# A change to a kernel

A Trainium2 kernel in raw Bass. Each change is traced through the code before it is run; then its result is given, and at the end why.

## The inputs

From the reference program:

~~~python
kernel_name = 'mk_adj_resnorm_d1_adj_512_bc9177'
_drawn_inputs = setup_inputs
def setup_inputs(seed: int = 0):
    np.random.seed(seed)
    _w = jnp.asarray
    def _rec_inputs():
        import jax
        import jax.numpy as jnp
        _gk = jax.random.key(seed)
        x = 7.22e-05 + 1 * jax.random.normal(jax.random.fold_in(_gk, 1), (16, 1024, 512), jnp.float32)
        _w = (1.0 + jnp.arange(1024, dtype=jnp.float32)) ** -0.5
        _w = _w / _w.mean()
        _pij = jnp.clip(0.00390625 * _w[:, None] * _w[None, :], 0.0, 1.0)
        _a = jax.random.uniform(jax.random.fold_in(_gk, 2), (16, 1024, 1024)) < _pij
        adj = _a.astype(jnp.int32)
        return x, adj
    x, adj = _rec_inputs()
    def _L0_gnn_setup():
        import jax, jax.numpy as jnp
        import numpy as np
        EMBED_DIM = 512
        N_HEADS = 8
        HEAD_DIM = EMBED_DIM // N_HEADS
        NEG_INF = -1000000000.0
        key = jax.random.key(seed)
        ks = jax.random.split(key, 10)
        bs, n_agents = (64, 256)
        inputs = jax.random.normal(ks[0], (bs, n_agents, EMBED_DIM), dtype=jnp.float32)
        adj = jax.random.randint(ks[1], (bs, n_agents, n_agents), 0, 2, dtype=jnp.int32)
        s = 1.0 / np.sqrt(EMBED_DIM)
        Wq = jax.random.normal(ks[2], (EMBED_DIM, EMBED_DIM), dtype=jnp.float32) * s
        Wk = jax.random.normal(ks[3], (EMBED_DIM, EMBED_DIM), dtype=jnp.float32) * s
        Wv = jax.random.normal(ks[4], (EMBED_DIM, EMBED_DIM), dtype=jnp.float32) * s
        Wo = jax.random.normal(ks[5], (EMBED_DIM, EMBED_DIM), dtype=jnp.float32) * s
        bq = jnp.zeros((EMBED_DIM,), jnp.float32)
        bk = jnp.zeros((EMBED_DIM,), jnp.float32)
        bv = jnp.zeros((EMBED_DIM,), jnp.float32)
        bo = jnp.zeros((EMBED_DIM,), jnp.float32)
        return {'inputs': inputs, 'adj': adj, 'Wq': Wq, 'bq': bq, 'Wk': Wk, 'bk': bk, 'Wv': Wv, 'bv': bv, 'Wo': Wo, 'bo': bo}
    _L0_gnn_all = _L0_gnn_setup()
    _L0_gnn_in = {k: v for k, v in _L0_gnn_all.items() if k in ('Wq', 'bq', 'Wk', 'bk', 'Wv', 'bv', 'Wo', 'bo', )}
    del _L0_gnn_all
    return {
        "x": x,
        "adj": adj,
        "L0_gnn_Wq": _L0_gnn_in["Wq"],
        "L0_gnn_bq": _L0_gnn_in["bq"],
        "L0_gnn_Wk": _L0_gnn_in["Wk"],
        "L0_gnn_bk": _L0_gnn_in["bk"],
        "L0_gnn_Wv": _L0_gnn_in["Wv"],
        "L0_gnn_bv": _L0_gnn_in["bv"],
        "L0_gnn_Wo": _L0_gnn_in["Wo"],
        "L0_gnn_bo": _L0_gnn_in["bo"],
    }
def setup_inputs(seed=0):
    import zlib
    import numpy as np
    out = dict(_drawn_inputs(seed))
    spreads = {'L0_gnn_bq': (0.0, 0.348),
     'L0_gnn_bk': (0.0, 0.8),
     'L0_gnn_bv': (0.0, 0.1),
     'L0_gnn_bo': (0.0, 0.1)}
    factors = {}
    for name, (base, spread) in spreads.items():
        noise = np.random.default_rng([zlib.crc32(name.encode()), seed]).standard_normal(out[name].shape)
        drawn = base * np.exp(spread * noise) if base else spread * noise
        out[name] = jnp.asarray(drawn.astype(out[name].dtype))
    for name, factor in factors.items():
        out[name] = (out[name] * factor).astype(out[name].dtype)
    return out
~~~

## The kernel

This version passes the check below. Parts that the changes do not touch are left out, as marked.

~~~python
import concourse.bass as bass
from concourse import mybir
from contextlib import ExitStack
F32 = mybir.dt.float32
F32R = mybir.dt.float32r
BF16 = mybir.dt.bfloat16
I32 = mybir.dt.int32
ALU = mybir.AluOpType
ACT = mybir.ActivationFunctionType
P = 128
BATCH, N, D = 16, 1024, 512
HEADS = 8
HD = D // HEADS
PAIRS = HEADS // 2
# ... lines 15 to 20 stand in the diff
TERMS = ((0, 0), (0, 1), (1, 0))
QH, QL, KH, KL = 0, 1, 2, 3
def until(engine, sem, r, per, count):
    if not isinstance(r, int):
        engine.wait_ge(sem, r * per + count)
    elif r * per + count > 0:
        engine.wait_ge(sem, r * per + count)
def one(b):
    return slice(b, b + 1) if isinstance(b, int) else bass.ds(b, 1)
def project(nc, xt, wq, bq, wk, bk, wv, bv, qk_all, v_all):
    ROUND = 2
    ROUNDS = BATCH // ROUND
    QK_ITEMS, V_ITEMS = 2 * PAIRS, QT // 2
    PER_HALF = QK_ITEMS + V_ITEMS
    ITEMS = 2 * PER_HALF
    BANKS = 8
    QK_RING, V_RING = 4, 2
    with ExitStack() as ctx:
        def sb(name, shape, dt):
            return ctx.enter_context(nc.sbuf_tensor(name, shape, dt))
        def sem(name):
            return ctx.enter_context(nc.semaphore(name))
        w_raw = sb("w_raw", [P, KD, D], F32)
        w_hi = sb("w_hi", [P, 3, KD, D], F32R)
        w_lo = sb("w_lo", [P, 3, KD, D], F32R)
        bias_qk = sb("bias_qk", [P, 2, PAIRS], F32)
        bias_v = sb("bias_v", [P, D], F32)
        x_raw = sb("x_raw", [P, KD, N], F32)
        xt_hi = sb("xt_hi", [P, 2, KD, N], F32R)
        xt_lo = sb("xt_lo", [P, 2, KD, N], F32R)
        out_qk = sb("out_qk", [P, QK_RING, 2, HALF], F32R)
        out_v = sb("out_v", [P, V_RING, D], F32)
        bank = [ctx.enter_context(nc.psum_tensor(f"bank{n}", [P, HALF], F32)) for n in range(BANKS)]
        w_in = sem("w_in")
        bias_in = sem("bias_in")
        w_hi_done = sem("w_hi_done")
        w_lo_done = sem("w_lo_done")
        x_in = [sem(f"x_raw_in{n}") for n in range(2)]
# ... lines 59 to 64 left out
        v_out = [sem(f"v_out{n}") for n in range(V_RING)]
        block = ctx.enter_context(nc.Block())
        def kind(n):
            half, m = n // PER_HALF, n % PER_HALF
            if m < QK_ITEMS:
                return half, (m // PAIRS, m % PAIRS), None
            return half, None, half * V_ITEMS + m - QK_ITEMS
# ... lines 72 to 75 left out
        def all_batches(engine, batch):
            for par in range(ROUND):
                batch(0, par)
            with engine.Fori(1, ROUNDS) as r:
                for par in range(ROUND):
                    batch(r, par)
        @block.sync
        def _(sp):
            def load_x(r, par):
                b = r * ROUND + par
                for half in range(2):
                    cols = slice(half * HALF, (half + 1) * HALF)
                    until(sp, x_split, r, 2 * ROUND, 2 * par + half - 1)
                    sp.nop(nofuse=True)
                    sp.dma_start(x_raw[:, :, cols],
                                 xt[one(b), :, cols].rearrange("o (k p) n -> p (o k) n", p=P)
                                 ).then_inc(x_in[half], 16)
            def load_w(n, w):
                if n:
                    sp.wait_ge(w_lo_done, n)
                sp.dma_start(w_raw[:, :, :], w.rearrange("(k p) n -> p k n", p=P)).then_inc(w_in, 16)
            def store(r, par, n):
                b = r * ROUND + par
                half, qk, tile = kind(n)
                until(sp, emptied, r, ROUND * ITEMS, par * ITEMS + n + 1)
                sp.nop(nofuse=True)
                if qk:
                    which, pair = qk
                    ring = qk_count(n) % QK_RING
                    sp.dma_start(qk_all[one(b), pair, :, 2 * which:2 * which + 2, half * HALF:(half + 1) * HALF]
# ... lines 106 to 113 stand in the diff
                    with nc.allow_non_contiguous_dma(reason="512 bias values, once"):
                        for n, v in enumerate((bq, bk)):
                            sp.dma_start(bias_qk[:, n, :], v.rearrange("(g p) -> p g", p=P)).then_inc(bias_in, 16)
                    sp.dma_start(bias_v[:, :], bv.rearrange("(a n) -> a n", a=1).to_broadcast([P, D])
                                 ).then_inc(bias_in, 16)
                    for n, w in enumerate((wq, wk, wv)):
                        load_w(n, w)
                for n in range(ITEMS):
                    if n == 1 and par == 0:
                        load_x(r, 1)
                    if n == 1 and par == 1:
                        load_x(r + 1, 0)
                    store(r, par, n)
            for par in range(ROUND):
                batch(0, par)
            with sp.Fori(1, ROUNDS - 1) as r:
                for par in range(ROUND):
                    batch(r, par)
            r = ROUNDS - 1
            for n in range(ITEMS):
                if n == 1:
                    load_x(r, 1)
                store(r, 0, n)
            for n in range(ITEMS):
                store(r, 1, n)
# ... lines 139 to 145 stand in the diff
                terms = [(a, b, k) for a, b in TERMS for k in range(KD)]
                for n, (a, b, k) in enumerate(terms):
                    lhs, rhs = parts(a, b, k)
                    last = nc.tensor.matmul(out, lhs, rhs, start=n == 0, stop=n == len(terms) - 1)
                last.then_inc(filled, 1)
            x, w = (xt_hi, xt_lo), (w_hi, w_lo)
            def batch(r, par):
                for n in range(ITEMS):
                    half, qk, tile = kind(n)
                    if n % PER_HALF == 0:
                        until(pe, x_split, r, 2 * ROUND, 2 * par + half + 1)
                    if r is 0 and par == 0 and half == 0 and n in (0, PAIRS, QK_ITEMS):
                        pe.wait_ge(w_lo_done, 1 + n // PAIRS)
                    until(pe, emptied, r, ROUND * ITEMS, par * ITEMS + n - BANKS + 1)
                    out = bank[n % BANKS][:, :]
                    if qk:
                        which, pair = qk
                        product(out, lambda i, j, k: (w[i][:, which, k, pair * P:(pair + 1) * P],
                                                      x[j][:, par, k, half * HALF:(half + 1) * HALF]))
# ... lines 165 to 168 left out
        def _(act):
            def split_x(r, par, half):
                until(act, x_in[half], r, 16 * ROUND, 16 * (par + 1))
                until(act, filled, r, ROUND * ITEMS, (par - 2) * ITEMS + (half + 1) * PER_HALF)
                cols = slice(half * HALF, (half + 1) * HALF)
                nc.scalar.activation(xt_hi[:, par, :, cols], x_raw[:, :, cols], ACT.Copy).then_inc(x_hi_done, 1)
            def high(r, par, n):
                half, qk, tile = kind(n)
                if not qk:
                    return
                which, pair = qk
                m = qk_count(n)
                until(act, qk_out[m % QK_RING], r, 16 * ROUND * 2 * QK_ITEMS // QK_RING,
                      16 + 16 * ((par * 2 * QK_ITEMS + m) // QK_RING))
                until(act, filled, r, ROUND * ITEMS, par * ITEMS + n + 1)
                nc.scalar.activation(out_qk[:, m % QK_RING, 0, :], bank[n % BANKS][:, :], ACT.Identity,
                                     bias=bias_qk[:, which, pair:pair + 1]).then_inc(high_done, 1)
            def batch(r, par, last=False):
                if r is 0 and par == 0:
                    split_x(0, 0, 0)
                    for n in range(3):
                        act.wait_ge(w_in, 16 * (n + 1))
                        nc.scalar.activation(w_hi[:, n, :, :], w_raw[:, :, :], ACT.Copy).then_inc(w_hi_done, 1)
                        if n == 0:
                            split_x(0, 0, 1)
                    act.wait_ge(bias_in, 48)
                for n in range(ITEMS):
                    high(r, par, n)
                    if n % PER_HALF == 3 and not last:
                        split_x(r if par == 0 else r + 1, 1 - par, n // PER_HALF)
            for par in range(ROUND):
                batch(0, par)
            with act.Fori(1, ROUNDS - 1) as r:
                for par in range(ROUND):
                    batch(r, par)
            batch(ROUNDS - 1, 0)
            batch(ROUNDS - 1, 1, last=True)
        @block.vector
        def _(dve):
# ... lines 208 to 214 stand in the diff
                nc.vector.tensor_tensor(xt_lo[:, par, :, cols], x_raw[:, :, cols],
                                        xt_hi[:, par, :, cols].bitcast(F32), ALU.subtract).then_inc(x_split, 1)
            def empty(r, par, n):
                half, qk, tile = kind(n)
                if qk:
                    which, pair = qk
                    m = qk_count(n)
                    until(dve, high_done, r, ROUND * 2 * QK_ITEMS, par * 2 * QK_ITEMS + m + 1)
                    nc.vector.scalar_tensor_tensor(out=out_qk[:, m % QK_RING, 1, :], in0=bank[n % BANKS][:, :],
                                                   scalar=bias_qk[:, which, pair:pair + 1],
# ... lines 225 to 232 stand in the diff
            def batch(r, par, last=False):
                if r is 0 and par == 0:
                    split_x(0, 0, 0)
                    for n in range(3):
                        dve.wait_ge(w_hi_done, n + 1)
                        nc.vector.tensor_tensor(w_lo[:, n, :, :], w_raw[:, :, :], w_hi[:, n, :, :].bitcast(F32),
                                                ALU.subtract).then_inc(w_lo_done, 1)
                        if n == 0:
                            split_x(0, 0, 1)
                    dve.wait_ge(bias_in, 48)
                for n in range(ITEMS):
                    empty(r, par, n)
                    if n % PER_HALF == 3 and not last:
                        split_x(r if par == 0 else r + 1, 1 - par, n // PER_HALF)
            for par in range(ROUND):
                batch(0, par)
            with dve.Fori(1, ROUNDS - 1) as r:
                for par in range(ROUND):
                    batch(r, par)
            batch(ROUNDS - 1, 0)
# ... lines 253 to 278 stand in the diff
        with engine.Fori(1, LAST) as r:
            for t in range(STEPS):
                slot(r, t)
        for t in range(STEPS + TAIL):
# ... lines 283 to 331 stand in the diff
        masks_made = sem("masks_made")
        scored = sem("scored")
        masked = sem("masked")
# ... lines 335 to 347 stand in the diff
        var_done = sem("var_done")
        std_done = sem("std_done")
        finished = sem("finished")
        z_free = [sem(f"z_free{n}") for n in range(Z_RING)]
        block = ctx.enter_context(nc.Block())
        def rows_of(t, b, q):
# ... lines 354 to 372 stand in the diff
                sp.dma_start(adj_in[:, n % 2, :], rows_of(adj, r + n // QT, n % QT)).then_inc(adj_in_done[n % 2], 16)
            def load_x(r, o):
                until(sp, summed, r, QT, o - 1)
                sp.nop(nofuse=True)
                sp.dma_start(x_res[:, o % 2, :], rows_of(x, r + o // QT, o % QT)).then_inc(x_in[o % 2], 16)
            def store(r, o):
                until(sp, finished, r, QT, o + 1)
# ... lines 380 to 433 stand in the diff
                until(pool, finished, r, QT, o)
                pool.nop(nofuse=True)
                nc.gpsimd.tensor_scalar(var_eps[:, :], mean_var[:, o % Z_RING, 1:2], LN_EPS, None,
                                        ALU.add).then_inc(var_done, 1)
                nc.gpsimd.tensor_scalar(neg_mean[:, :], mean_var[:, o % Z_RING, 0:1], -1.0, None,
                                        ALU.mult).then_inc(var_done, 1)
                until(pool, var_done, r, 2 * QT, 2 * (o + 1))
                nc.gpsimd.tensor_tensor(inv_std[:, :], var_eps[:, :], half_power[:, :], ALU.pow).then_inc(std_done, 1)
                until(pool, std_done, r, QT, o + 1)
# ... lines 443 to 465 stand in the diff
                    for n, (a, b) in enumerate(TERMS):
# ... lines 467 to 529 stand in the diff
                until(act, masked, r, TILES, 2 * t + head + 1)
# ... lines 531 to 632 stand in the diff
        'L0_gnn_Wo', 'L0_gnn_bo']
def kernel(**inputs):
    import numpy as _np
    import concourse.bacc as _bacc
    from concourse import mybir as _mybir
    from concourse.bass_utils import run_bass_kernel_spmd as _run
    inputs = dict(inputs)
    inputs['x_t'] = _np.swapaxes(_np.asarray(inputs['x']), 1, 2)
    nc = _bacc.Bacc("TRN2", target_bir_lowering=False, num_devices=1)
    arrays, args = {}, []
    for name in _INS:
        a = _np.ascontiguousarray(inputs[name])
        arrays[f"in_{name}_dram"] = a
        args.append(nc.dram_tensor(f"in_{name}_dram", a.shape, _mybir.dt.from_np(a.dtype), kind="ExternalInput").ap())
    out = nc.dram_tensor("out_0_dram", (BATCH, N, D), _mybir.dt.float32, kind="ExternalOutput").ap()
# ... lines 648 to 650 left out
~~~

## The check

Each version is built for the chip and then run in the instruction-level simulator with its race detector on. The run must end, and the outputs must be finite and agree with the reference within bounds. A version can fail by a data race, a semaphore race, a deadlock, NaN or inf, wrong values, a read of memory that it has not written, or a refusal by the build. The simulator fills memory that was never written with NaN and refuses most reads of bytes that still belong to an earlier tile.

## Change 1, to the kernel above

~~~diff
--- before.py
+++ after.py
@@ -15,6 +15,9 @@
 KD = D // P
 QT = N // P
 HALF = 512
+BLK = 32
+KB = P // BLK
+FJ = N // BLK
 SCALE = HD ** -0.5
 MASKED = -1e30
 LN_EPS = 1e-5
@@ -106,8 +109,10 @@
                                  .rearrange("o p w n -> p (o w) n"),
                                  out_qk[:, ring, :, :].bitcast(F32)).then_inc(qk_out[ring], 16)
                 else:
-                    sp.dma_start(v_all[one(b), tile * P:(tile + 1) * P, :].rearrange("o p n -> p (o n)"),
-                                 out_v[:, tile % V_RING, :]).then_inc(v_out[tile % V_RING], 16)
+                    for a in range(KB):
+                        sp.dma_start(v_all[one(b), :, :, KB * tile + a, :].rearrange("o g c d -> c (o g) d"),
+                                     out_v[a * BLK:(a + 1) * BLK, tile % V_RING, :].rearrange("c (g d) -> c g d", g=PAIRS)
+                                     ).then_inc(v_out[tile % V_RING], 16)
             def batch(r, par):
                 if isinstance(r, int) and par == 0:
                     load_x(r, 0)
@@ -139,7 +144,7 @@
             for n in range(QK_RING):
                 sp.wait_ge(qk_out[n], 16 + BATCH * 2 * QK_ITEMS // QK_RING * 16)
             for n in range(V_RING):
-                sp.wait_ge(v_out[n], 16 + BATCH * QT // V_RING * 16)
+                sp.wait_ge(v_out[n], KB * 16 + BATCH * QT // V_RING * KB * 16)
         @block.tensor
         def _(pe):
             def product(out, parts):
@@ -208,7 +213,7 @@
             for n in range(QK_RING):
                 dve.nop().then_inc(qk_out[n], 16)
             for n in range(V_RING):
-                dve.nop().then_inc(v_out[n], 16)
+                dve.nop().then_inc(v_out[n], KB * 16)
             def split_x(r, par, half):
                 until(dve, x_hi_done, r, 2 * ROUND, 2 * par + half + 1)
                 cols = slice(half * HALF, (half + 1) * HALF)
@@ -225,8 +230,8 @@
                                                    in1=out_qk[:, m % QK_RING, 0, :].bitcast(F32),
                                                    op0=ALU.add, op1=ALU.subtract).then_inc(emptied, 1)
                 else:
-                    until(dve, v_out[tile % V_RING], r, 16 * ROUND * QT // V_RING,
-                          16 + 16 * ((par * QT + tile) // V_RING))
+                    until(dve, v_out[tile % V_RING], r, KB * 16 * ROUND * QT // V_RING,
+                          KB * 16 + KB * 16 * ((par * QT + tile) // V_RING))
                     until(dve, filled, r, ROUND * ITEMS, par * ITEMS + n + 1)
                     nc.vector.tensor_tensor(out_v[:, tile % V_RING, :], bank[n % BANKS][:, :], bias_v[:, :],
                                             ALU.add).then_inc(emptied, 1)
@@ -253,26 +258,23 @@
             batch(ROUNDS - 1, 1, last=True)
 def attend(nc, x, adj, wo, bo, qk_all, v_all, out):
     FIRST, LAST = 0, BATCH - 1
-    STEPS = PAIRS * QT
+    HALVES = 2
+    T = 4
+    UNITS = HALVES * PAIRS
+    STEPS = UNITS * T
     TILES = 2 * STEPS
-    UNIT = 2
-    PARTS = 4
-    UNITS = STEPS // UNIT
-    PU = QT // UNIT
-    CH = UNIT * P
-    AHEAD = 3
-    TAIL = 16
-    RING = 4
-    Z_RING = 4
-    WO_SLOT = 8
+    CHUNKS = ((0, 11), (11, 22), (22, FJ))
+    NC = len(CHUNKS)
+    AHEAD = 2
+    RING = 2
+    Z_RING = 2
+    TAIL = 26
     def out_slot(o):
-        return o // QT * STEPS + 30 + 11 * (o % QT) // 7
-    def mask_slot(n):
-        return 3 * QT - 1 + n
+        return o // T * (STEPS // HALVES) + 23 + T * (o % T)
     def outs_of(r, t, shift=0):
         return [o for o in range(-QT if r is not FIRST else 0, QT) if out_slot(o) + shift == t]
     def masks_of(r, t, shift=0):
-        return [n for n in range(QT) if mask_slot(n) + shift == t] if r is not LAST else []
+        return [n for n in range(QT if r is not LAST else QT // HALVES) if T * n + 1 + shift == t]
     def rounds(engine, slot):
         for t in range(-AHEAD, STEPS):
             slot(FIRST, t)
@@ -283,49 +285,52 @@
             slot(LAST, t)
     def there(r, n, per):
         return not (r is FIRST and n < 0) and not (r is LAST and n >= per)
+    def q_tile(t):
+        t %= STEPS
+        return t // (T * PAIRS) * T + t % T
     with ExitStack() as ctx:
         def sb(name, shape, dt):
             return ctx.enter_context(nc.sbuf_tensor(name, shape, dt))
-        def pb(name, shape, dt):
-            return ctx.enter_context(nc.psum_tensor(name, shape, dt))
         def sem(name):
             return ctx.enter_context(nc.semaphore(name))
         wo_hi = sb("wo_hi", [P, PAIRS, D], F32R)
         wo_lo = sb("wo_lo", [P, PAIRS, D], F32R)
-        bias_o = sb("bias_o", [P, D], F32)
-        ident = sb("ident", [P, P], F32)
-        qk = sb("qk", [P, 2, 4, N], F32R)
-        v_pair = sb("v_pair", [P, 2, QT, P], F32)
+        bias_pad = sb("bias_pad", [P, D], F32R)
+        ones = sb("ones", [P, P], F32R)
+        q_part = sb("q_part", [P, 2, 2, T * P], F32R)
+        k_part = sb("k_part", [P, 2, 2, N], F32R)
+        v_block = sb("v_block", [P, FJ, P], F32)
         adj_in = sb("adj_in", [P, 2, N], I32)
         mask = sb("mask", [P, QT, N], BF16)
         prob = sb("prob", [P, RING, 2, N], F32)
         neg_max = sb("neg_max", [P, RING, 2], F32)
         row_sum = sb("row_sum", [P, RING, 2], F32)
         row_inv = sb("row_inv", [P, RING, 2], F32)
-        prob_t = sb("prob_t", [P, 2, QT, 2, CH], F32)
-        att_hi = sb("att_hi", [P, PAIRS, N], F32R)
-        att_lo = sb("att_lo", [P, PAIRS, N], F32R)
+        one_col = sb("one_col", [P, 1], F32)
+        prob_t = sb("prob_t", [P, 2, 2, FJ, T, BLK], F32)
+        att = sb("att", [P, HALVES, PAIRS, T * P], F32)
+        att_hi = sb("att_hi", [P, 2, PAIRS, P], F32R)
+        att_lo = sb("att_lo", [P, 2, PAIRS, P], F32R)
         x_res = sb("x_res", [P, 2, D], F32)
         z = sb("z", [P, Z_RING, D], F32)
-        wo_raw = z
         stats = sb("stats", [P, 6], F32)
         mean_var = sb("mean_var", [P, Z_RING, 2], F32)
         half_power = sb("half_power", [P, 1], F32)
         var_eps = sb("var_eps", [P, 1], F32)
         neg_mean = sb("neg_mean", [P, 1], F32)
         inv_std = sb("inv_std", [P, 1], F32)
-        score = [pb(f"score{n}", [P, N], F32) for n in range(2)]
-        turned = [pb(f"turned{n}", [P, HALF], F32) for n in range(2)]
-        mixed = pb("mixed", [P, HALF], F32)
-        outp = pb("outp", [P, HALF], F32)
+        wo_raw = att[:, 0, :, :]
+        bias_raw = att[:, 1, 0, :]
+        score = [ctx.enter_context(nc.psum_tensor(f"score{n}", [P, N], F32)) for n in range(2)]
+        mixed = ctx.enter_context(nc.psum_tensor("mixed", [P, KB, HALF], F32))
+        outp = mixed[:, 0, :]
         wo_in = sem("wo_in")
         bias_in = sem("bias_o_in")
+        consts = sem("consts")
         wo_hi_done = sem("wo_hi_done")
         wo_lo_done = sem("wo_lo_done")
-        ident_zero = sem("ident_zero")
-        ident_done = sem("ident_done")
         qk_in = [sem(f"qk_in{n}") for n in range(2)]
-        v_in = [sem(f"v_in{n}") for n in range(2)]
+        v_in = [sem(f"v_in{n}") for n in range(NC)]
         adj_in_done = [sem(f"adj_in_done{n}") for n in range(2)]
         x_in = [sem(f"x_in{n}") for n in range(2)]
         edges_made = sem("edges_made")
@@ -335,13 +340,13 @@
         exped = sem("exped")
         inverted = sem("inverted")
         normed = sem("normed")
-        transposed = sem("transposed")
-        kept = [sem("kept_low"), sem("kept_high")]
-        mixed_done = sem("mixed_done")
+        turned = sem("turned")
+        part_mixed = sem("part_mixed")
+        att_kept = sem("att_kept")
         att_hi_done = sem("att_hi_done")
-        att_done = sem("att_done")
+        att_lo_done = sem("att_lo_done")
         projected = sem("projected")
-        biased = sem("biased")
+        clipped = sem("clipped")
         summed = sem("summed")
         stat_done = sem("stat_done")
         ready = sem("ready")
@@ -354,19 +359,25 @@
             return t[one(b), q * P:(q + 1) * P, :].rearrange("o p n -> p (o n)")
         @block.sync
         def _(sp):
-            def load_qk(r, g):
-                until(sp, scored, r, STEPS, (g - 1) * QT)
+            def load_qk(r, u):
+                b, half, g = r + u // UNITS, u % UNITS // PAIRS, u % PAIRS
+                until(sp, scored, r, STEPS, (u - 1) * T)
                 sp.nop(nofuse=True)
-                sp.dma_start(qk[:, g % 2, :, :].bitcast(F32),
-                             qk_all[one(r + g // PAIRS), g % PAIRS, :, :, :].rearrange("o p w n -> p (o w) n")
-                             ).then_inc(qk_in[g % 2], 16)
-            def load_v(r, g):
-                until(sp, mixed_done, r, UNITS, (g - 1) * PU)
+                sp.dma_start(q_part[:, u % 2, :, :].bitcast(F32),
+                             qk_all[one(b), g, :, QH:QL + 1, half * T * P:(half + 1) * T * P]
+                             .rearrange("o p w n -> p (o w) n")).then_inc(qk_in[u % 2], 16)
+                sp.dma_start(k_part[:, u % 2, :, :].bitcast(F32),
+                             qk_all[one(b), g, :, KH:KL + 1, :].rearrange("o p w n -> p (o w) n")
+                             ).then_inc(qk_in[u % 2], 16)
+            def load_v(r, u, c):
+                b, g = r + u // UNITS, u % PAIRS
+                lo, hi = CHUNKS[c]
+                until(sp, part_mixed, r, UNITS * NC, (u - 1) * NC + c + 1)
                 sp.nop(nofuse=True)
-                cols = slice(g % PAIRS * P, (g % PAIRS + 1) * P)
-                sp.dma_start(v_pair[:, g % 2, :, :],
-                             v_all[one(r + g // PAIRS), :, cols].rearrange("o (t p) d -> p (o t) d", p=P)
-                             ).then_inc(v_in[g % 2], 16)
+                for i in range(KB):
+                    sp.dma_start(v_block[i * BLK:(i + 1) * BLK, lo:hi, :],
+                                 v_all[one(b), g, :, lo:hi, :].rearrange("o c j d -> c (o j) d")
+                                 ).then_inc(v_in[c], 16)
             def load_adj(r, n):
                 until(sp, masks_made, r, QT, n - 1)
                 sp.nop(nofuse=True)
@@ -380,54 +391,67 @@
                 sp.nop(nofuse=True)
                 sp.dma_start(rows_of(out, r + o // QT, o % QT), z[:, o % Z_RING, :]).then_inc(z_free[o % Z_RING], 16)
             load_qk(FIRST, 0)
-            for n in range(QT):
+            for n in range(T):
                 load_adj(FIRST, n)
-                if n == 3:
-                    load_v(FIRST, 0)
+            for c in range(NC):
+                load_v(FIRST, 0, c)
             load_qk(FIRST, 1)
-            sp.dma_start(wo_raw[:, :, :], wo.rearrange("(g p) n -> p g n", p=P)).then_inc(wo_in, 16)
-            sp.dma_start(bias_o[:, :], bo.rearrange("(a n) -> a n", a=1).to_broadcast([P, D])).then_inc(bias_in, 16)
-            load_v(FIRST, 1)
+            sp.dma_start(wo_raw, wo.rearrange("(g p) n -> p g n", p=P)).then_inc(wo_in, 16)
+            sp.dma_start(bias_raw, bo.rearrange("(a n) -> a n", a=1).to_broadcast([P, D])).then_inc(bias_in, 16)
             def slot(r, t):
-                g = (t + 10) // QT
-                if (t + 10) % QT == 0 and there(r, g, PAIRS) and not (r is FIRST and g < 2):
-                    load_qk(r, g)
-                g = (t + 6) // QT
-                if (t + 6) % QT == 0 and there(r, g, PAIRS) and not (r is FIRST and g < 2):
-                    load_v(r, g)
+                if (t + 6) % T == 0:
+                    u = (t + 6) // T
+                    if there(r, u, UNITS) and not (r is FIRST and u < 2):
+                        load_qk(r, u)
+                if (t - 1) % T < NC:
+                    u, c = (t - 1) // T, (t - 1) % T
+                    if there(r, u, UNITS) and not (r is FIRST and u < 1):
+                        load_v(r, u, c)
                 for n in masks_of(r, t, -3):
-                    load_adj(r, QT + n)
-                for o in outs_of(r, t, -3):
+                    load_adj(r, T + n)
+                for o in outs_of(r, t, -2):
                     load_x(r, o)
-                for o in outs_of(r, t, 3):
+                for o in outs_of(r, t, 6):
                     store(r, o)
             rounds(sp, slot)
             for n in range(Z_RING):
                 sp.wait_ge(z_free[n], 16 + BATCH * QT // Z_RING * 16)
         @block.gpsimd
         def _(pool):
-            nc.gpsimd.memset(ident[:, :], 0.0).then_inc(ident_zero, 1)
-            pool.wait_ge(ident_zero, 1)
-            nc.gpsimd.affine_select(out=ident[:, :], in_=ident[:, :], compare_op=ALU.not_equal, fill=1.0,
-                                    base=0, pattern=[[-1, P]], channel_multiplier=1).then_inc(ident_done, 1)
-            nc.gpsimd.memset(half_power[:, :], -0.5).then_inc(ident_done, 1)
+            nc.gpsimd.memset(bias_pad[:, :].bitcast(F32), 0.0).then_inc(consts, 1)
+            nc.gpsimd.memset(ones[:, :].bitcast(F32), 1.0).then_inc(consts, 1)
+            nc.gpsimd.memset(half_power[:, :], -0.5).then_inc(consts, 1)
+            nc.gpsimd.memset(one_col[:, :], 1.0).then_inc(consts, 1)
             def make_mask(r, n):
-                until(pool, adj_in_done[n % 2], r, QT // 2 * 16, QT // 2 * 16 + (n // 2 + 1) * 16)
-                until(pool, masked, r, TILES, 2 * ((PAIRS - 1) * QT + n + 1))
+                until(pool, adj_in_done[n % 2], r, QT // 2 * 16, (T + n) // 2 * 16 + 16)
+                until(pool, masked, r, TILES, TILES // HALVES * (n // T))
                 pool.nop(nofuse=True)
-                nc.gpsimd.tensor_scalar(mask[:, n, :], adj_in[:, n % 2, :], 1.0, 0.0, ALU.min, ALU.max
-                                        ).then_inc(edges_made, 1)
+                m = mask[:, (T + n) % QT, :]
+                nc.gpsimd.tensor_scalar(m, adj_in[:, n % 2, :], 1.0, 0.0, ALU.min, ALU.max).then_inc(edges_made, 1)
                 until(pool, edges_made, r, QT, n + 1)
                 pool.nop(nofuse=True)
-                nc.gpsimd.tensor_scalar(mask[:, n, :], mask[:, n, :], -MASKED, MASKED, ALU.mult, ALU.add
-                                        ).then_inc(masks_made, 1)
+                nc.gpsimd.tensor_scalar(m, m, -MASKED, MASKED, ALU.mult, ALU.add).then_inc(masks_made, 1)
             def normalise(r, t, head):
-                if head == 0:
-                    until(pool, inverted, r, STEPS, t + 1)
-                    pool.nop(nofuse=True)
+                inv = row_inv[:, t % RING, head:head + 1]
+                until(pool, exped, r, TILES, 2 * t + head + 1)
+                pool.nop(nofuse=True)
+                nc.gpsimd.tensor_tensor(inv, one_col[:, :], row_sum[:, t % RING, head:head + 1], ALU.divide
+                                        ).then_inc(inverted, 1)
+                until(pool, inverted, r, TILES, 2 * t + head + 1)
+                pool.nop(nofuse=True)
                 part = prob[:, t % RING, head, :]
-                nc.gpsimd.tensor_scalar(part, part, row_inv[:, t % RING, head:head + 1], 1.0,
-                                        ALU.mult, ALU.mult).then_inc(normed, 1)
+                nc.gpsimd.tensor_scalar(part, part, inv, 1.0, ALU.mult, ALU.mult).then_inc(normed, 1)
+            def split_low(r, o):
+                until(pool, att_hi_done, r, QT, o + 1)
+                q = o % QT
+                nc.gpsimd.tensor_tensor(att_lo[:, o % 2, :, :], att[:, q // T, :, q % T * P:(q % T + 1) * P],
+                                        att_hi[:, o % 2, :, :].bitcast(F32), ALU.subtract).then_inc(att_lo_done, 1)
+            def add_x(r, o):
+                zo = z[:, o % Z_RING, :]
+                until(pool, clipped, r, QT, o + 1)
+                until(pool, x_in[o % 2], r, QT // 2 * 16, (o // 2 + 1) * 16)
+                pool.nop(nofuse=True)
+                nc.gpsimd.tensor_tensor(zo, zo, x_res[:, o % 2, :], ALU.add).then_inc(summed, 1)
             def finish(r, o):
                 zo = z[:, o % Z_RING, :]
                 until(pool, ready, r, QT, o + 1)
@@ -443,23 +467,26 @@
                 pool.nop(nofuse=True)
                 nc.gpsimd.tensor_scalar(zo, zo, neg_mean[:, :], inv_std[:, :], ALU.add, ALU.mult
                                         ).then_inc(finished, 1)
-            pool.wait_ge(ident_done, 2)
+            pool.wait_ge(consts, 4)
             def slot(r, t):
-                if there(r, t + AHEAD - 2, STEPS):
+                if there(r, t + 1, STEPS):
                     for head in range(2):
-                        normalise(r, t + AHEAD - 2, head)
+                        normalise(r, t + 1, head)
+                for o in outs_of(r, t, -1):
+                    split_low(r, o)
                 for o in outs_of(r, t, 1):
+                    add_x(r, o)
+                for o in outs_of(r, t, 4):
                     finish(r, o)
                 for n in masks_of(r, t):
                     make_mask(r, n)
             rounds(pool, slot)
         @block.tensor
         def _(pe):
-            pe.wait_ge(ident_done, 2)
             def scores(r, t):
-                g, q = t // QT, t % QT
-                if q == 0:
-                    until(pe, qk_in[g % 2], r, PAIRS // 2 * 16, (g // 2 + 1) * 16)
+                u = t // T
+                if t % T == 0:
+                    until(pe, qk_in[u % 2], r, UNITS // 2 * 32, (u // 2 + 1) * 32)
                 until(pe, masked, r, TILES, 2 * t)
                 for half in range(2):
                     cols = slice(half * HALF, (half + 1) * HALF)
@@ -467,63 +494,48 @@
                         for head in range(2):
                             rows = slice(head * HD, (head + 1) * HD)
                             last = nc.tensor.matmul(score[head][:, cols],
-                                                    qk[rows, g % 2, QH + a, q * P:(q + 1) * P],
-                                                    qk[rows, g % 2, KH + b, cols],
+                                                    q_part[rows, u % 2, a, t % T * P:(t % T + 1) * P],
+                                                    k_part[rows, u % 2, b, cols],
                                                     start=n == 0, stop=n == len(TERMS) - 1)
                 last.then_inc(scored, 1)
-            def turn(r, t, head):
-                m = 2 * t + head
-                until(pe, normed, r, TILES, m + 1)
-                for half in range(2):
-                    until(pe, kept[half], r, TILES, m)
-                    for n in range(4):
-                        k = half * 4 + n
-                        last = nc.tensor.transpose(turned[half][:, n * P:(n + 1) * P],
-                                                   prob[:, t % RING, head, k * P:(k + 1) * P], ident[:, :])
-                    last.then_inc(transposed, 1)
-            def mix(r, u, part):
-                g = u // PU
-                if part == 0:
-                    if u % PU == 0:
-                        until(pe, v_in[g % 2], r, PAIRS // 2 * 16, (g // 2 + 1) * 16)
-                    for half in range(2):
-                        until(pe, kept[half], r, TILES, (u + 1) * 2 * UNIT)
-                    until(pe, att_done, r, UNITS, u)
-                for k in range(QT // PARTS * part, QT // PARTS * (part + 1)):
-                    for head in range(2):
-                        rows = slice(head * HD, (head + 1) * HD)
-                        last = nc.tensor.matmul(mixed[rows, 0:CH], v_pair[:, g % 2, k, rows],
-                                                prob_t[:, u % 2, k, head, :], start=k == 0, stop=k == QT - 1)
-                if part == PARTS - 1:
-                    last.then_inc(mixed_done, 1)
+            def mix(r, u, c):
+                until(pe, v_in[c], r, UNITS * KB * 16, (u + 1) * KB * 16)
+                if c == 0:
+                    until(pe, turned, r, TILES, (u + 1) * 2 * T)
+                    until(pe, att_kept, r, UNITS, u)
+                for j in range(*CHUNKS[c]):
+                    for i in range(KB):
+                        rows = slice(i * BLK, (i + 1) * BLK)
+                        for head in range(2):
+                            cols = slice(head * HD, (head + 1) * HD)
+                            last = nc.tensor.matmul(mixed[cols, i, 0:T * BLK], v_block[rows, j, cols],
+                                                    prob_t[rows, u % 2, head, j, :, :].rearrange("p t r -> p (t r)"),
+                                                    start=j == 0, stop=j == FJ - 1)
+                last.then_inc(part_mixed, 1)
             def project_out(r, o):
-                q = o % QT
                 if r is FIRST and o == 0:
-                    pe.wait_ge(wo_lo_done, 1)
-                until(pe, att_done, r, UNITS, o // QT * UNITS + (PAIRS - 1) * PU + q // UNIT + 1)
-                until(pe, biased, r, QT, o)
-                att, w = (att_hi, att_lo), (wo_hi, wo_lo)
+                    pe.wait_ge(wo_lo_done, 2)
+                until(pe, att_lo_done, r, QT, o + 1)
+                until(pe, att_kept, r, UNITS, out_slot(o) // T)
+                att_part, w = (att_hi, att_lo), (wo_hi, wo_lo)
+                nc.tensor.matmul(outp, ones[:, :], bias_pad[:, :], start=True, stop=False)
                 terms = [(a, c, g) for a, c in TERMS for g in range(PAIRS)]
                 for n, (a, c, g) in enumerate(terms):
-                    last = nc.tensor.matmul(outp[:, :], att[a][:, g, q * P:(q + 1) * P], w[c][:, g, :],
-                                            start=n == 0, stop=n == len(terms) - 1)
+                    last = nc.tensor.matmul(outp, att_part[a][:, o % 2, g, :], w[c][:, g, :],
+                                            start=False, stop=n == len(terms) - 1)
                 last.then_inc(projected, 1)
             def slot(r, t):
-                u = t // UNIT - 1
                 if there(r, t + AHEAD, STEPS):
                     scores(r, t + AHEAD)
-                for head in range(2):
-                    if t >= 0 and there(r, t, STEPS):
-                        turn(r, t, head)
-                    if there(r, u, UNITS):
-                        mix(r, u, t % UNIT * 2 + head)
+                u, c = t // T - 1, t % T
+                if c < NC and there(r, u, UNITS):
+                    if c == 0:
+                        for o in outs_of(r, t, 1):
+                            until(pe, clipped, r, QT, o + 1)
+                    mix(r, u, c)
                 for o in outs_of(r, t):
                     project_out(r, o)
             rounds(pe, slot)
-        def turned_out(half, t, head):
-            return prob_t[:, t // UNIT % 2, half * 4:half * 4 + 4, head, t % UNIT * P:(t % UNIT + 1) * P]
-        def att_part(att, u):
-            return att[:, u // PU % PAIRS, u % PU * CH:(u % PU + 1) * CH]
         @block.scalar
         def _(act):
             def exponential(r, t, head):
@@ -531,102 +543,101 @@
                 part = prob[:, t % RING, head, :]
                 nc.scalar.activation(part, part, ACT.Exp, bias=neg_max[:, t % RING, head:head + 1], scale=-1.0,
                                      accum_out=row_sum[:, t % RING, head:head + 1]).then_inc(exped, 1)
-            def keep_low(r, t, head):
-                until(act, transposed, r, 2 * TILES, 2 * (2 * t + head) + 1)
-                if t % UNIT == 0 and head == 0:
-                    until(act, mixed_done, r, UNITS, t // UNIT - 1)
-                nc.scalar.activation(turned_out(0, t, head), turned[0][:, :].rearrange("p (k n) -> p k n", k=4),
-                                     ACT.Copy).then_inc(kept[0], 1)
-            def att_high(r, u):
-                until(act, mixed_done, r, UNITS, u + 1)
-                if u % UNITS < PU:
-                    until(act, projected, r, QT, u // UNITS * QT + UNIT * (u % PU + 1) - QT)
-                nc.scalar.activation(att_part(att_hi, u), mixed[:, 0:CH], ACT.Copy).then_inc(att_hi_done, 1)
+            def keep_att(r, u):
+                half, g = u % UNITS // PAIRS, u % PAIRS
+                if r is FIRST and u == 0:
+                    act.wait_ge(wo_lo_done, 2)
+                until(act, part_mixed, r, UNITS * NC, (u + 1) * NC)
+                if g == 0:
+                    until(act, att_lo_done, r, QT, (u // PAIRS - 1) * T)
+                nc.scalar.activation(att[:, half, g, :].rearrange("p (t i r) -> p i t r", t=T, i=KB),
+                                     mixed[:, :, 0:T * BLK].rearrange("p i (t r) -> p i t r", t=T),
+                                     ACT.Copy).then_inc(att_kept, 1)
+            def split_high(r, o):
+                until(act, att_kept, r, UNITS, (o // T + 1) * PAIRS)
+                until(act, projected, r, QT, o - 1)
+                q = o % QT
+                nc.scalar.activation(att_hi[:, o % 2, :, :], att[:, q // T, :, q % T * P:(q % T + 1) * P],
+                                     ACT.Copy).then_inc(att_hi_done, 1)
+            def clip(r, o):
+                until(act, projected, r, QT, o + 1)
+                until(act, z_free[o % Z_RING], r, QT // Z_RING * 16, (o // Z_RING + 1) * 16)
+                nc.scalar.activation(z[:, o % Z_RING, :], outp, ACT.Relu).then_inc(clipped, 1)
+            act.wait_ge(wo_in, 16)
+            act.wait_ge(bias_in, 16)
+            act.wait_ge(consts, 4)
+            nc.scalar.activation(wo_hi[:, :, :], wo_raw, ACT.Copy).then_inc(wo_hi_done, 1)
+            for p in (0, BLK):
+                nc.scalar.activation(bias_pad[p:p + 1, :], bias_raw[p:p + 1, :], ACT.Copy).then_inc(wo_hi_done, 1)
             def slot(r, t):
-                u = t // UNIT - 2
-                if t % UNIT == 0 and there(r, u, UNITS):
-                    att_high(r, u)
-                for head in range(2):
-                    if there(r, t + AHEAD - 1, STEPS):
-                        exponential(r, t + AHEAD - 1, head)
-                    if t >= 0 and there(r, t, STEPS):
-                        keep_low(r, t, head)
-                if r is FIRST and t == WO_SLOT:
-                    act.wait_ge(wo_in, 16)
-                    nc.scalar.activation(wo_hi[:, :, :], wo_raw[:, :, :], ACT.Copy).then_inc(wo_hi_done, 1)
+                if there(r, t + 1, STEPS):
+                    exponential(r, t + 1, 0)
+                u = t // T - 1
+                if t % T == NC and there(r, u, UNITS):
+                    keep_att(r, u)
+                for o in outs_of(r, t, 1):
+                    clip(r, o)
+                if there(r, t + 1, STEPS):
+                    exponential(r, t + 1, 1)
+                for o in outs_of(r, t, -1):
+                    split_high(r, o)
             rounds(act, slot)
         @block.vector
         def _(dve):
+            for n in range(Z_RING):
+                dve.nop().then_inc(z_free[n], 16)
             def first_mask(n):
                 dve.wait_ge(adj_in_done[n % 2], (n // 2 + 1) * 16)
                 nc.vector.tensor_scalar(mask[:, n, :], adj_in[:, n % 2, :], 0.0, MASKED,
                                         ALU.is_le, ALU.mult).then_inc(masks_made, 1)
             def mask_and_max(r, t, head):
-                q = t % QT
                 if head == 0:
-                    if r is FIRST and t < QT:
+                    if r is FIRST and t < T:
                         first_mask(t)
-                    if t % STEPS < QT:
-                        until(dve, masks_made, r, QT, t // STEPS * QT + q + 1)
+                    if t // T % PAIRS == 0:
+                        until(dve, masks_made, r, QT, t // STEPS * QT + q_tile(t) + 1)
                     until(dve, scored, r, STEPS, t + 1)
-                until(dve, transposed, r, 2 * TILES, 2 * (2 * (t - RING) + head + 1))
+                until(dve, turned, r, TILES, 2 * (t - RING) + head + 1)
                 dve.nop(nofuse=True)
                 nc.vector.tensor_tensor_reduce(out=prob[:, t % RING, head, :], in0=score[head][:, :],
-                                               in1=mask[:, q, :], scale=-SCALE, scalar=3e38,
+                                               in1=mask[:, q_tile(t), :], scale=-SCALE, scalar=3e38,
                                                op0=ALU.add, op1=ALU.min,
                                                accum_out=neg_max[:, t % RING, head:head + 1]).then_inc(masked, 1)
-            def invert(r, t):
-                until(dve, exped, r, TILES, 2 * (t + 1))
-                nc.vector.reciprocal(row_inv[:, t % RING, :], row_sum[:, t % RING, :]).then_inc(inverted, 1)
-            def keep_high(r, t, head):
-                until(dve, transposed, r, 2 * TILES, 2 * (2 * t + head + 1))
-                if t % UNIT == 0 and head == 0:
-                    until(dve, mixed_done, r, UNITS, t // UNIT - 1)
-                nc.vector.tensor_copy(turned_out(1, t, head), turned[1][:, :].rearrange("p (k n) -> p k n", k=4)
-                                      ).then_inc(kept[1], 1)
-            def att_low(r, u):
-                until(dve, att_hi_done, r, UNITS, u + 1)
-                nc.vector.tensor_tensor(att_part(att_lo, u), mixed[:, 0:CH], att_part(att_hi, u).bitcast(F32),
-                                        ALU.subtract).then_inc(att_done, 1)
-            def add_norm(r, o):
+            def turn(r, t, head):
+                until(dve, normed, r, TILES, 2 * t + head + 1)
+                u = t // T
+                if t % T == 0 and head == 0:
+                    until(dve, part_mixed, r, UNITS * NC, (u - 1) * NC)
+                nc.vector.transpose(prob_t[:, u % 2, head, :, t % T, :],
+                                    prob[:, t % RING, head, :].rearrange("p (j c) -> p j c", j=FJ)
+                                    ).then_inc(turned, 1)
+            def moments(r, o):
                 zo = z[:, o % Z_RING, :]
-                if r is FIRST and o == 0:
-                    dve.wait_ge(bias_in, 16)
-                until(dve, projected, r, QT, o + 1)
-                until(dve, z_free[o % Z_RING], r, QT // Z_RING * 16, (o // Z_RING + 1) * 16)
-                nc.vector.tensor_tensor(zo, outp[:, :], bias_o[:, :], ALU.add).then_inc(biased, 1)
-                until(dve, biased, r, QT, o + 1)
-                until(dve, x_in[o % 2], r, QT // 2 * 16, (o // 2 + 1) * 16)
-                nc.vector.scalar_tensor_tensor(out=zo, in0=zo, scalar=0.0, in1=x_res[:, o % 2, :],
-                                               op0=ALU.max, op1=ALU.add).then_inc(summed, 1)
                 until(dve, summed, r, QT, o + 1)
                 nc.vector.bn_stats(out=stats[:, :], in_=zo).then_inc(stat_done, 1)
                 until(dve, stat_done, r, QT, o + 1)
                 dve.nop(nofuse=True)
                 nc.vector.bn_aggr(out=mean_var[:, o % Z_RING, :], in_=stats[:, :]).then_inc(ready, 1)
-            for n in range(Z_RING):
-                dve.nop().then_inc(z_free[n], 16)
             def slot(r, t):
-                u = t // UNIT - 2
-                if there(r, t + AHEAD - 2, STEPS):
-                    invert(r, t + AHEAD - 2)
-                if t % UNIT == 0 and there(r, u, UNITS):
-                    att_low(r, u)
                 for head in range(2):
-                    if there(r, t + AHEAD, STEPS):
-                        mask_and_max(r, t + AHEAD, head)
+                    if there(r, t + 1, STEPS):
+                        mask_and_max(r, t + 1, head)
+                if r is FIRST and t == -1:
+                    dve.wait_ge(wo_hi_done, 3)
+                    nc.vector.tensor_tensor(wo_lo[:, :, :], wo_raw, wo_hi[:, :, :].bitcast(F32),
+                                            ALU.subtract).then_inc(wo_lo_done, 1)
+                    nc.vector.tensor_tensor(bias_pad[BLK:BLK + 1, :], bias_raw[BLK:BLK + 1, :],
+                                            bias_pad[BLK:BLK + 1, :].bitcast(F32), ALU.subtract
+                                            ).then_inc(wo_lo_done, 1)
+                for head in range(2):
                     if t >= 0 and there(r, t, STEPS):
-                        keep_high(r, t, head)
-                if r is FIRST and t == WO_SLOT:
-                    dve.wait_ge(wo_hi_done, 1)
-                    nc.vector.tensor_tensor(wo_lo[:, :, :], wo_raw[:, :, :], wo_hi[:, :, :].bitcast(F32),
-                                            ALU.subtract).then_inc(wo_lo_done, 1)
-                for o in outs_of(r, t):
-                    add_norm(r, o)
+                        turn(r, t, head)
+                for o in outs_of(r, t, 3):
+                    moments(r, o)
             rounds(dve, slot)
 def build(nc, x, xt, adj, wq, bq, wk, bk, wv, bv, wo, bo, out):
     qk_all = nc.dram_tensor("qk_all", (BATCH, PAIRS, P, 4, N), F32, kind="Internal").ap()
-    v_all = nc.dram_tensor("v_all", (BATCH, N, D), F32, kind="Internal").ap()
+    v_all = nc.dram_tensor("v_all", (BATCH, PAIRS, BLK, FJ, P), F32, kind="Internal").ap()
     project(nc, xt, wq, bq, wk, bk, wv, bv, qk_all, v_all)
     attend(nc, x, adj, wo, bo, qk_all, v_all, out)
 _INS = ['x', 'x_t', 'adj', 'L0_gnn_Wq', 'L0_gnn_bq', 'L0_gnn_Wk', 'L0_gnn_bk', 'L0_gnn_Wv', 'L0_gnn_bv',
~~~

### Trace

**Step 1. Hunks in order.**
- Constants `BLK`=32, `KB`=4, `FJ`=32.
- `project`: the V store becomes four DMAs per tile into a blocked `v_all`; every `v_out` count is scaled by `KB`.
- `attend` geometry: `T`=4, `UNITS`=8, `STEPS`=32, `RING`=2, `Z_RING`=2, new `out_slot` and mask slots.
- Buffers: `q_part`, `k_part`, `v_block`, `prob_t`, `att`, `bias_pad`, `ones`. `wo_raw` and `bias_raw` alias `att`; `outp` aliases bank 0 of `mixed`.
- Semaphores: `consts`, `turned`, `part_mixed`, `att_kept`, `att_lo_done`, `clipped`.
- SP: new load order, with weights after the adjacency and V loads.
- Pool: divides, splits the low part, adds x.
- PE: transposes removed, row-tiled `mix`, bias through a matmul.
- ACT: weight conversion moved into a prelude; `keep_att`, `split_high`, `clip`.
- DVE: 32x32 transposes; weight low part at slot -1.
- `v_all` has shape (16, 4, 32, 32, 128).

**Step 2. V store counts.** Each tile issues four DMAs of 16, so 64 per tile on `v_out[tile % 2]`. The preset is `KB * 16` = 64. Tile 2 waits for 64+64*1 = 128, which is the preset plus tile 0. The final wait is 64+16*4*64 = 4160, matching 64 tiles per slot. The layout gives `v_all[b,g,c,j,d]` = V[32j+c, 128g+d]. These counts agree.

**Step 3. Space.** The large SBUF tensors in `attend` total 199168 bytes per partition, `prob_t` being 65536 of them, and the small ones add well under 1 KiB. The usable limit is about 212992. PSUM holds `score` on four banks and `mixed` on four, which fills eight. Space is not a fault.

**Step 4. Mix algebra and row tiles.** A 32x32 transpose puts prob[32i+r, 32j+c] at partition 32i+c, column r. `v_block` repeats the same 32 rows in each of four partition groups. The product for row group i goes to `mixed[cols, i, ...]`, so each row tile has its own bank. The Trainium skill's tensor engine tiling and PSUM pages forbid two row tiles in one bank at once; the index `i` in the output avoids that. The two heads occupy different quadrants, so `start=j == 0` of one does not clear the other's bits.

**Step 5. Start-up order, traced by hand.** Does every engine get past its prelude?

SP runs `load_qk(FIRST, 0)` (count -4, no wait), then `for n in range(T): load_adj(FIRST, n)`. Inside it is `until(sp, masks_made, r, QT, n - 1)`:
- n=0: count -1, no wait.
- n=1: count 0, no wait.
- n=2: waits for `masks_made` >= 1.
- n=3: waits for `masks_made` >= 2.

Only after these four come the `load_v` calls, `load_qk(FIRST, 1)` and `sp.dma_start(wo_raw, ...).then_inc(wo_in, 16)`.

ACT begins with `act.wait_ge(wo_in, 16)`, before any slot. It cannot issue `wo_hi` or an exponential until SP passes n=3.

PE at slot -2 issues `scores(0)`: `qk_in[0]` >= 32 is met by the first two loads and `masked` >= 0 needs no wait. `scored` becomes 1. At slot -1, `scores(1)` waits for `masked` >= 2.

DVE at slot -2 has `there(FIRST, -1)` false, so nothing runs. At slot -1 it runs `mask_and_max(r, 0, 0)`, whose `first_mask(0)` raises `masks_made` to 1, then both heads of step 0, so `masked` = 2. Next, still in slot -1, stands:

`if r is FIRST and t == -1: dve.wait_ge(wo_hi_done, 3)`

`first_mask(1)` belongs to `mask_and_max(r, 1, 0)`, which is reached in slot 0, after this wait.

**Step 6. Can anything else raise `masks_made` to 2?** The only other writer is Pool's `make_mask`, with slot `T * n + 1`, so n=0 runs at slot 1. It needs `adj_in_done[0]` >= 4//2*16+16 = 48, meaning three loads on that buffer; SP has issued at most two (n=0 and n=2). Pool is also stopped earlier: at slot -1 it runs `normalise(0, head 0)`, which waits for `exped` >= 1 from an ACT still in its prelude. So `masks_made` stays at 1.

The cycle is closed: SP at `load_adj(FIRST, 3)` needs `masks_made` >= 2; DVE needs `wo_hi_done` >= 3 first; ACT needs `wo_in` >= 16 first; SP issues that load only after `load_adj(FIRST, 3)`. The values do not depend on timing, since each wait sits ahead of its successor in its engine's own program order. `wo_hi_done` has no other increment than the three in ACT's prelude.

**Step 7. The end of the run, briefly.** `project_out` waits `until(pe, att_kept, r, UNITS, out_slot(o) // T)`. For the last batch, o=4 has `out_slot` = 39, and 39//4 = 9, so the target is 15*8+9 = 129. `keep_att` is the only increment and is guarded by `there(r, u, UNITS)`, giving 16*8 = 128 in all. This wait could not be met either. In earlier batches the same output is o=-4 of the next round, with target r*8+1, which unit 0 of that round supplies; only the tail is short.

**Step 8. Remaining places.**
- `prob` ring: `mask_and_max(t)` waits for `turned` >= 2(t-2)+head+1, which covers the slot's last reader.
- `stats`: Pool's `finish(o)` waits for `ready` and precedes `add_x(o+1)`, whose `summed` gates the next `bn_stats`.
- `att` over `wo_raw`: `keep_att` for unit 0 waits for `wo_lo_done` >= 2.
- `bias_pad` rows 0 and 32: the zero fill is closed by `act.wait_ge(consts, 4)`, and the DVE operands all start on partition 32.
- `outp` over bank 0: mix chunk 0 waits for `clipped`, while `att_kept` in `project_out` covers the reader before it.

The Trainium skill gives DVE transposes as 32x32 blocks, which fits the use here. It does not say whether a three-dimensional fp32 operand is accepted, so a build refusal remains a small possibility.

**Step 9. Weighing.** Two unmet waits were found. The start-up cycle SP–DVE–ACT comes first and holds on every schedule; the tail wait for 129 is a second, independent hang. No earlier race or illegal access was found in `project` or in the few instructions before the cycle. The forecast is that the run stops with engines waiting on each other near the start of `attend`.

Verdict before the run: it deadlocks (chance of passing: 2 in 100).

### Result

The version was refused by the build.

~~~text
AssertionError: tensor_tensor on nc.gpsimd: divide with in0 dt.float32, in1 dt.float32 and out dt.float32 has no Pool-engine datapath: with a floating-point out the Pool engine runs only pow, or add, subtract and mult on floating-point inputs (neuron-cc: NCC_IBIR766 "the Pool engine only supports pow/add/subtract/mult for float TensorTensor", or NCC_IXCG966 / NCC_IXCG083 when in0 is a 32- or 64-bit integer); use nc.vector.tensor_tensor
  line 483, in _: rounds(pool, slot)
  line 280, in rounds: slot(FIRST, t)
  line 474, in slot: normalise(r, t + 1, head)
  line 438, in normalise: nc.gpsimd.tensor_tensor(inv, one_col[:, :], row_sum[:, t % RING, head:head + 1], ALU.divide
~~~

## Trying a fix

The message refuses `ALU.divide` on Pool with float32 operands; `normalise` brings it in through `one_col` over `row_sum`. Pool keeps the reciprocal through the permitted `pow` with exponent -1, the form `finish` uses. Four waiting faults lie behind it. Steps 5 and 6 found the start-up cycle, so the weight loads must precede the adjacency loads. Step 7 found the target 129, so it needs a cap at `UNITS`, with `clipped` guarding `outp` once mixing ends. `masks_of` with shift -3 puts n=0 at slot -2, which later rounds never visit: their first adjacency load needs n=8 at slot 30. Finally, Pool's first `masks_made` increment is unordered with `first_mask(3)`, so `load_adj(FIRST, 5)` may count the wrong one; a `masked` floor of 8 orders them.

~~~diff
--- before.py
+++ after.py
@@ -275,5 +275,5 @@
         return [o for o in range(-QT if r is not FIRST else 0, QT) if out_slot(o) + shift == t]
     def masks_of(r, t, shift=0):
-        return [n for n in range(QT if r is not LAST else QT // HALVES) if T * n + 1 + shift == t]
+        return [n for n in range(QT + 1 if r is not LAST else QT // HALVES) if T * n + 1 + shift == t]
     def rounds(engine, slot):
         for t in range(-AHEAD, STEPS):
@@ -307,5 +307,5 @@
         row_sum = sb("row_sum", [P, RING, 2], F32)
         row_inv = sb("row_inv", [P, RING, 2], F32)
-        one_col = sb("one_col", [P, 1], F32)
+        minus_one = sb("minus_one", [P, 1], F32)
         prob_t = sb("prob_t", [P, 2, 2, FJ, T, BLK], F32)
         att = sb("att", [P, HALVES, PAIRS, T * P], F32)
@@ -392,4 +392,6 @@
                 sp.dma_start(rows_of(out, r + o // QT, o % QT), z[:, o % Z_RING, :]).then_inc(z_free[o % Z_RING], 16)
             load_qk(FIRST, 0)
+            sp.dma_start(wo_raw, wo.rearrange("(g p) n -> p g n", p=P)).then_inc(wo_in, 16)
+            sp.dma_start(bias_raw, bo.rearrange("(a n) -> a n", a=1).to_broadcast([P, D])).then_inc(bias_in, 16)
             for n in range(T):
                 load_adj(FIRST, n)
@@ -397,6 +399,4 @@
                 load_v(FIRST, 0, c)
             load_qk(FIRST, 1)
-            sp.dma_start(wo_raw, wo.rearrange("(g p) n -> p g n", p=P)).then_inc(wo_in, 16)
-            sp.dma_start(bias_raw, bo.rearrange("(a n) -> a n", a=1).to_broadcast([P, D])).then_inc(bias_in, 16)
             def slot(r, t):
                 if (t + 6) % T == 0:
@@ -422,8 +422,8 @@
             nc.gpsimd.memset(ones[:, :].bitcast(F32), 1.0).then_inc(consts, 1)
             nc.gpsimd.memset(half_power[:, :], -0.5).then_inc(consts, 1)
-            nc.gpsimd.memset(one_col[:, :], 1.0).then_inc(consts, 1)
+            nc.gpsimd.memset(minus_one[:, :], -1.0).then_inc(consts, 1)
             def make_mask(r, n):
                 until(pool, adj_in_done[n % 2], r, QT // 2 * 16, (T + n) // 2 * 16 + 16)
-                until(pool, masked, r, TILES, TILES // HALVES * (n // T))
+                until(pool, masked, r, TILES, max(2 * T, TILES // HALVES * (n // T)))
                 pool.nop(nofuse=True)
                 m = mask[:, (T + n) % QT, :]
@@ -436,5 +436,5 @@
                 until(pool, exped, r, TILES, 2 * t + head + 1)
                 pool.nop(nofuse=True)
-                nc.gpsimd.tensor_tensor(inv, one_col[:, :], row_sum[:, t % RING, head:head + 1], ALU.divide
+                nc.gpsimd.tensor_tensor(inv, row_sum[:, t % RING, head:head + 1], minus_one[:, :], ALU.pow
                                         ).then_inc(inverted, 1)
                 until(pool, inverted, r, TILES, 2 * t + head + 1)
@@ -517,5 +517,6 @@
                     pe.wait_ge(wo_lo_done, 2)
                 until(pe, att_lo_done, r, QT, o + 1)
-                until(pe, att_kept, r, UNITS, out_slot(o) // T)
+                until(pe, att_kept, r, UNITS, min(out_slot(o) // T, UNITS))
+                until(pe, clipped, r, QT, o)
                 att_part, w = (att_hi, att_lo), (wo_hi, wo_lo)
                 nc.tensor.matmul(outp, ones[:, :], bias_pad[:, :], start=True, stop=False)
~~~

`pow` is in the message's own list and already runs on Pool with the same [P, 1] shape, so the refusal should go. The moved loads let ACT finish its prelude before DVE waits, the cap makes the tail target 128, and the added slot-30 load supplies adjacency tile 4 of each later batch. The floor of 8 needs only DVE's slot 2, which needs nothing later from Pool. What remains is an unseen refusal, of the three-dimensional transpose or the 32-row matmul tiles. Chance of passing: 62 in 100.

The patched version passed the check.

The run confirms that `ALU.pow` builds on Pool; it was not run on a chip. The patch cures the refusal and keeps the reciprocal on Pool. None of the other edits was tested alone. "the weight loads must precede the adjacency loads" is too strong: the stall is at `load_adj(FIRST, 3)`, so standing before that call suffices. The moved loads do not make ACT finish before DVE waits; they let ACT's prelude end without anything from DVE's slot 0, so that DVE's wait can end. The wait on `clipped` need not be new ordering: `att_lo_done` at `o + 1` follows `split_high(o)`, which ACT issues after `clip(o - 1)`. The floor `2 * T` is over-ordering after `FIRST`, where Pool alone makes the masks.

## Why change 1 failed

The deciding rule comes from the message: an ALU operation has to have a datapath on the engine that issues it, for the operands' dtypes. Before the change these values were inverted by `nc.vector.reciprocal(row_inv[:, t % RING, :], row_sum[:, t % RING, :])`, an operation on the vector engine, so Pool's limit never applied. A row sum to the power -1 is its reciprocal.

On a chip. The build refuses this version, so no program exists and nothing reaches a chip.

The trace in hindsight. Step 8 should have met it. The trace only noted in step 1 that "Pool: divides"; no step quoted the `ALU.divide` line or tested the operation on its engine. Step 9 looked before the cycle for races and illegal accesses only, so its claim that the start-up cycle "comes first" is false: the build's refusal does. The kernel before the change used Pool's `tensor_tensor` with `ALU.pow` for `inv_std` and left the reciprocal on `nc.vector`, a contrast that called for the question.

The two hangs traced in steps 5 to 7 follow from the printed waits, but this version was refused before it could reach them. Step 9's verdict of a deadlock therefore named the wrong failure. The patched version mends both waits.

Step 6 was right that DVE and Pool are the two writers of `masks_made`, but no step asked whether their first increments are ordered, or whether slot -2 of `load_adj` exists after the first round. Step 8's doubt about the three-dimensional transpose is settled for the check: the patched version keeps it and passes.

To carry over. When a change moves arithmetic to another engine, check each ALU operation against what that engine runs for the operand dtypes. On Pool, by this message, a `tensor_tensor` with a floating-point output allows only pow, or add, subtract and mult on floating-point inputs.
